# A change to a kernel

A Trainium2 kernel in Tile for eight cores. Each change is traced through the code before it is run; then its result is given, and at the end why.

## The inputs

From the reference program:

~~~python
kernel_name = 'mk_macaron_d1_jaxref_r8_359144'
~~~

The reference program's inputs, by name, type and shape, before any split over the cores:

~~~text
L0_attn_x: bfloat16 [2, 1024, 128]
L0_attn_Wq: bfloat16 [16, 128, 64]
L0_attn_Wk: bfloat16 [16, 128, 64]
L0_attn_Wv: bfloat16 [16, 128, 64]
L0_attn_Wo: bfloat16 [1024, 128]
L0_attn_gamma: bfloat16 [128]
L0_attn_beta: bfloat16 [128]
L0_ffn_shared_w1: bfloat16 [512, 128]
L0_ffn_shared_b1: bfloat16 [512]
L0_ffn_shared_w2: bfloat16 [128, 512]
L0_ffn_shared_b2: bfloat16 [128]
L0_ffn_router_w: bfloat16 [8, 128]
L0_ffn_router_b: bfloat16 [8]
L0_ffn_spec_w1: bfloat16 [8, 512, 128]
L0_ffn_spec_b1: bfloat16 [8, 512]
L0_ffn_spec_w2: bfloat16 [8, 128, 512]
L0_ffn_spec_b2: bfloat16 [8, 128]
~~~

## The kernel

This version passes the check below.

~~~python
from contextlib import ExitStack
from concourse import mybir, bass
F32 = mybir.dt.float32
BF = mybir.dt.bfloat16
U32 = mybir.dt.uint32
AF = mybir.ActivationFunctionType
OP = mybir.AluOpType
ENG = mybir.EngineType
GROUPS = [list(range(8))]
ALL = ("core_a", "core_b", "hbm")
def input_shard_spec():
    return {
        "L0_attn_x": (None, ALL, None),
        "L0_attn_Wq": (ALL, None, None),
        "L0_attn_Wk": (ALL, None, None),
        "L0_attn_Wv": (ALL, None, None),
        "L0_attn_Wo": (ALL, None),
    }
def kernel(tc, ins, outs):
    nc = tc.nc
    PS = bass.MemoryType.PSUM
    with (
        tc.tile_pool(name="const", bufs=1) as cp,
        tc.tile_pool(name="hbuf", bufs=7) as hp,
        tc.tile_pool(name="pbuf", bufs=4) as pp,
        tc.tile_pool(name="ps", bufs=2, space=PS) as ps_s,
        tc.tile_pool(name="pw", bufs=2, space=PS) as ps_w,
        tc.tile_pool(name="po", bufs=2, space=PS) as ps_o,
        tc.manual_schedule(engines={ENG.PE, ENG.Activation, ENG.DVE, ENG.Pool, ENG.SP}),
    ):
        Kernel(nc, tc, ins, outs, cp, hp, pp, ps_s, ps_w, ps_o).run()
class Kernel:
    def __init__(self, nc, tc, ins, outs, cp, hp, pp, ps_s, ps_w, ps_o):
        self.nc, self.tc, self.ins, self.out = nc, tc, ins, outs[0]
        self.cp, self.hp, self.pp, self.ps_s, self.ps_w, self.ps_o = cp, hp, pp, ps_s, ps_w, ps_o
        self.uid = 0
    def T(self, shape, dt, name):
        self.uid += 1
        return self.cp.tile(shape, dt, name=f"{name}_{self.uid}")
    def loads(self):
        nc, ins, T = self.nc, self.ins, self.T
        self.x0 = T([128, 2, 128], BF, "x0")
        nc.sync.dma_start(out=self.x0[:], in_=ins["L0_attn_x"].rearrange("b p d -> p b d"))
        w1_e, w2_e = ins["L0_ffn_spec_w1"], ins["L0_ffn_spec_w2"]
        self.w1raw, self.w2 = [None] * 9, [None] * 9
        def tr1(lo, hi):
            t = T([128, (hi - lo) * 512], BF, "w1T")
            nc.sync.dma_start_transpose(out=t[:], in_=w1_e[lo - 1 : hi - 1].rearrange("e f d -> (e f) d"))
            for e in range(lo, hi):
                self.w1raw[e] = t[:, (e - lo) * 512 : (e - lo + 1) * 512]
        def tr2(lo, hi):
            t = T([128, 4, (hi - lo) * 128], BF, "w2T")
            nc.sync.dma_start_transpose(out=t[:], in_=w2_e[lo - 1 : hi - 1].rearrange("e d f -> (e d) f"))
            for e in range(lo, hi):
                self.w2[e] = t[:, :, (e - lo) * 128 : (e - lo + 1) * 128]
        self.w1p = T([128, 9, 512], BF, "w1p")
        self.rw = T([8, 128], BF, "rw")
        self.rb = T([8, 1], BF, "rb")
        self.zero = T([128, 512], BF, "zero")
        nc.vector.memset(self.zero[:], 0.0)
        self.b2 = T([128, 128], BF, "b2")
        nc.vector.memset(self.b2[:], 0.0)
        tr1(1, 3)
        tr1(3, 5)
        nc.scalar.dma_start(out=self.rw[:], in_=ins["L0_ffn_router_w"][:, :])
        nc.scalar.dma_start(out=self.rb[:], in_=ins["L0_ffn_router_b"].rearrange("(e o) -> e o", o=1))
        tr1(5, 7)
        tr1(7, 9)
        tr2(1, 5)
        tr2(5, 7)
        tr2(7, 9)
        self.w1n, self.w2n = T([128, 4, 128], BF, "w1n"), T([128, 512], BF, "w2n")
        self.w2[0] = T([128, 4, 128], BF, "w2s")
        self.wq, self.wk, self.wv = (T([128, 2, 64], BF, n) for n in ("wq", "wk", "wv"))
        self.wo = T([128, 128], BF, "wo")
        nc.sync.dma_start(out=self.wq[:], in_=ins["L0_attn_Wq"].rearrange("h d e -> d h e"))
        nc.sync.dma_start(out=self.wk[:], in_=ins["L0_attn_Wk"].rearrange("h d e -> d h e"))
        nc.sync.dma_start(out=self.wv[:], in_=ins["L0_attn_Wv"].rearrange("h d e -> d h e"))
        nc.sync.dma_start(out=self.wo[:], in_=ins["L0_attn_Wo"][:, :])
        self.gam, self.bet = T([128, 128], BF, "gam"), T([128, 128], BF, "bet")
        nc.sync.dma_start(out=self.gam[:], in_=ins["L0_attn_gamma"].rearrange("(o d) -> o d", o=1).to_broadcast([128, 128]))
        nc.sync.dma_start(out=self.bet[:], in_=ins["L0_attn_beta"].rearrange("(o d) -> o d", o=1).to_broadcast([128, 128]))
    def consts(self):
        nc, ins, T = self.nc, self.ins, self.T
        self.ident = T([128, 128], BF, "ident")
        nc.vector.memset(self.ident[:], 0.0)
        self.amat = T([128, 128], BF, "amat")
        nc.vector.memset(self.amat[:], 0.0)
        self.mhalf = T([128, 2], F32, "mhalf")
        nc.vector.memset(self.mhalf[:], -0.5)
        self.vaug = [T([128, 8, 2, 65], BF, f"vaug{b}") for b in range(2)]
        self.xnb = [T([128, 128], BF, f"xnb{b}") for b in range(2)]
        self.combp = [T([128, 128], BF, f"combp{b}") for b in range(2)]
        for b in range(2):
            nc.vector.memset(self.xnb[b][:, 127:128], 1.0)
            nc.vector.memset(self.combp[b][:], 0.0)
            nc.vector.memset(self.combp[b][:, 8:9], 1.0)
        i = self.ident[:]
        a = self.amat[:]
        nc.gpsimd.affine_select(out=a, in_=a, pattern=[[0, 128]], compare_op=OP.not_equal, fill=-1.0, base=-127, channel_multiplier=1)
        nc.gpsimd.affine_select(out=a, in_=a, pattern=[[-1, 128]], compare_op=OP.not_equal, fill=1.0, base=0, channel_multiplier=1)
        nc.gpsimd.affine_select(out=i, in_=i, pattern=[[-1, 128]], compare_op=OP.not_equal, fill=1.0, base=0, channel_multiplier=1)
        self.tri = T([128, 128], BF, "tri")
        nc.vector.memset(self.tri[:], 0.0)
        nc.gpsimd.affine_select(out=self.tri[:], in_=self.tri[:], pattern=[[1, 128]], compare_op=OP.is_ge, fill=-1e30, base=0, channel_multiplier=-1)
        nc.gpsimd.dma_start(out=self.w1p[127:128, 0, :], in_=ins["L0_ffn_shared_b1"].rearrange("(o f) -> o f", o=1))
        nc.gpsimd.dma_start(out=self.w1p[127:128, 1:9, :], in_=ins["L0_ffn_spec_b1"].rearrange("(o e) f -> o e f", o=1))
        self.negi = T([128, 128], BF, "negi")
        nc.vector.memset(self.negi[:], 0.0)
        self.iota8 = T([128, 2, 2, 8], F32, "iota8")
        for b in range(2):
            nc.vector.memset(self.vaug[b][:, :, :, 64:65], 1.0)
        nc.vector.memset(self.osend[0][:, 128:130], 0.0)
        self.rhl = T([8, 2, 128], BF, "rhl")
        nc.vector.memset(self.rhl[:, 1, 127:128], 0.0)
        warm = T([128, 1], F32, "warm")
        nc.scalar.activation(warm[:], self.mhalf[:, 0:1], AF.Gelu_apprx_tanh)
    def late_consts(self):
        nc, ins = self.nc, self.ins
        nc.gpsimd.dma_start(out=self.w1n[:], in_=ins["L0_ffn_shared_w1"].rearrange("(p c) d -> p c d", c=4))
        nc.gpsimd.dma_start(out=self.w2n[:], in_=ins["L0_ffn_shared_w2"][:, :])
        n = self.negi[:]
        nc.gpsimd.affine_select(out=n, in_=n, pattern=[[-1, 128]], compare_op=OP.not_equal, fill=-1.0, base=0, channel_multiplier=1)
        nc.gpsimd.iota(self.iota8[:], pattern=[[0, 4], [1, 8]], base=0, channel_multiplier=0, allow_small_or_imprecise_dtypes=True)
        nc.gpsimd.dma_start(out=self.b2[0:8, :], in_=ins["L0_ffn_spec_b2"][:, :])
        nc.gpsimd.dma_start(out=self.b2[8:9, :], in_=ins["L0_ffn_shared_b2"].rearrange("(o d) -> o d", o=1))
    def prep_shared(self, on_act):
        nc = self.nc
        pw = self.ps_w.tile([128, 512], F32, name="pw", tag="w")
        for c in range(4):
            out = pw[0:127, :].rearrange("d (p c) -> d c p", c=4)[:, c, :]
            nc.tensor.matmul(out, lhsT=self.w1n[:, c, 0:127], rhs=self.ident[:], start=True, stop=False)
            nc.tensor.matmul(out, lhsT=self.w1n[:, c, 127:128].to_broadcast([128, 127]), rhs=self.negi[:], start=False, stop=True)
        (nc.scalar.copy if on_act else nc.vector.tensor_copy)(self.w1p[0:127, 0, :], pw[0:127, :])
    def prep_shared2(self, on_act):
        nc = self.nc
        pt = self.ps_w.tile([128, 4, 128], BF, name="pt4", tag="w")
        for c in range(4):
            nc.tensor.transpose(pt[:, c, :], self.w2n[:, c * 128 : (c + 1) * 128], self.ident[:])
        (nc.scalar.copy if on_act else nc.vector.tensor_copy)(self.w2[0][:], pt[:])
    def router(self):
        nc = self.nc
        nc.scalar.copy(self.rhl[:, 0, 0:127], self.rw[:, 0:127])
        nc.scalar.copy(self.rhl[:, 0, 127:128], self.rb[:])
        nc.scalar.mul(self.rhl[:, 1, 0:127], self.rw[:, 127:128].to_broadcast([8, 127]), -1.0)
    def router_T(self):
        nc, T, rhl = self.nc, self.T, self.rhl
        prt = self.ps_w.tile([128, 2, 8], BF, name="prt", tag="w")
        for k in range(2):
            nc.tensor.transpose(prt[:, k, :], rhl[:, k, :], self.ident[0:8, 0:8])
        self.rT = T([128, 2, 8], BF, "rT")
        nc.vector.tensor_copy(self.rT[:], prt[:])
    def rstd(self, srcs, eps):
        nc, T = self.nc, self.T
        n = len(srcs)
        mv = T([128, n, 2], F32, "mv")
        for i, s in enumerate(srcs):
            st = T([128, 6], F32, "st")
            nc.vector.bn_stats(st[:], s)
            nc.vector.bn_aggr(mv[:, i, :], st[:])
        return self.rs(mv, n, eps)
    def rs(self, mv, n, eps):
        nc, T = self.nc, self.T
        rs = T([128, n], F32, "rs")
        ve = T([128, n], F32, "ve")
        nc.vector.tensor_scalar_add(ve[:], mv[:, :, 1], eps)
        nc.gpsimd.tensor_tensor(rs[:], ve[:], self.mhalf[:, 0:n], op=OP.pow)
        return [(mv[:, i, 0:1], rs[:, i : i + 1]) for i in range(n)]
    def normal(self, out, src, m):
        self.nc.vector.tensor_scalar(out, src, m[0], m[1], op0=OP.subtract, op1=OP.mult)
    def transposed(self, src, out):
        pt = self.ps_w.tile([128, 128], BF, name="pt", tag="w")
        self.nc.tensor.transpose(pt[:], src, self.ident[:])
        self.nc.vector.tensor_copy(out, pt[:])
    def logits(self, xnT, n, between=None, tag="w"):
        nc, T = self.nc, self.T
        pl = (self.ps_s if tag == "s" else self.ps_w).tile([128, n, 8], F32, name="pl", tag=tag)
        m8 = T([128, n, 8], F32, "m8")
        for i in range(n):
            for k in range(2):
                nc.tensor.matmul(pl[:, i, :], lhsT=xnT[i][:], rhs=self.rT[:, k, :], start=(k == 0), stop=(k == 1))
        lg = T([128, n, 8], F32, "lg")
        nc.vector.tensor_copy(lg[:], pl[:])
        if between:
            between()
        for i in range(n):
            nc.vector.max(m8[:, i, :], lg[:, i, :])
        df = T([128, n], F32, "df")
        nc.vector.tensor_tensor(df[:], m8[:, :, 0], m8[:, :, 1], op=OP.subtract)
        return lg, m8, df
    def top2(self, lg, m8, df, n, between=None):
        nc, T = self.nc, self.T
        th, ix = T([128, n], F32, "th"), T([128, n, 8], U32, "ix")
        nc.scalar.activation(th[:], df[:], AF.Tanh, scale=0.5)
        for i in range(n):
            nc.vector.max_index(ix[:, i, :], m8[:, i, :], lg[:, i, :])
        if between:
            between()
        ixf = T([128, n, 2], F32, "ixf")
        nc.vector.tensor_copy(ixf[:], ix[:, :, 0:2])
        eq = T([128, n, 2, 8], F32, "eq")
        wide = ixf[:].rearrange("p n (k o) -> p n k o", o=1).to_broadcast([128, n, 2, 8])
        nc.vector.tensor_tensor(eq[:], self.iota8[:, 0:n], wide, op=OP.is_equal)
        return th, eq
    def gate_weights(self, th, eq, n, halves, rows=True):
        nc, T = self.nc, self.T
        gw = T([128, n, 2], F32, "gw")
        nc.vector.tensor_scalar(gw[:, :, 0], th[:], 0.25, 0.25, op0=OP.mult, op1=OP.add)
        nc.vector.tensor_scalar(gw[:, :, 1], th[:], -0.25, 0.25, op0=OP.mult, op1=OP.add)
        wide = gw[:].rearrange("p n (k o) -> p n k o", o=1).to_broadcast([128, n, 2, 8])
        nc.vector.tensor_tensor(eq[:], eq[:], wide, op=OP.mult)
        return self.gate_rows(self.gate_sum(eq, n), halves) if rows else None
    def gate_sum(self, eq, n):
        comb = self.T([128, n, 8], F32, "comb")
        self.nc.vector.tensor_tensor(comb[:], eq[:, :, 0, :], eq[:, :, 1, :], op=OP.add)
        return comb
    def gate_rows(self, comb, halves):
        nc = self.nc
        for i, b in enumerate(halves):
            nc.vector.tensor_copy(self.combp[b][:, 0:8], comb[:, i, :])
        return {b: comb[:, i, :] for i, b in enumerate(halves)}
    def gate_transposes(self, halves):
        nc = self.nc
        out = {}
        for b in halves:
            cT = self.T([128, 128], BF, "cT")
            self.transposed(self.combp[b][:], cT[:])
            out[b] = cT
        return out
    def warm(self, n, tag="s"):
        if n:
            pz = {"s": self.ps_s, "w": self.ps_w, "o": self.ps_o}[tag].tile([128, 512], F32, name="pz", tag=tag)
            for _ in range(n):
                self.nc.tensor.matmul(pz[:], lhsT=self.zero[:, 0:128], rhs=self.zero[:], start=True, stop=True)
    def prep(self, e, on_act, tag="w"):
        nc = self.nc
        pw = (self.ps_w if tag == "w" else self.ps_o).tile([128, 512], F32, name="pw", tag=tag)
        nc.tensor.matmul(pw[:], lhsT=self.amat[:], rhs=self.w1raw[e], start=True, stop=True)
        if on_act:
            nc.scalar.copy(self.w1p[0:127, e, :], pw[0:127, :])
        else:
            nc.vector.tensor_copy(self.w1p[0:127, e, :], pw[0:127, :])
    def up(self, es, xnT, n):
        ph = self.ps_s.tile([128, 4 * len(es), n], F32, name="ph", tag="s")
        for k, e in enumerate(es):
            for c in range(4):
                self.nc.tensor.matmul(ph[:, 4 * k + c, :], lhsT=self.w1p[:, e, c * 128 : (c + 1) * 128], rhs=xnT, start=True, stop=True)
        return ph
    def gelu(self, ph, es, n):
        hb = self.hp.tile([128, 4 * len(es), n], BF, name="hb", tag="h")
        self.nc.scalar.activation(hb[:], ph[:], AF.Gelu_apprx_tanh)
        return hb
    def down(self, hb, es, b, cT, tag="o"):
        nc = self.nc
        py = (self.ps_w if tag == "w" else self.ps_o).tile([128, len(es), 128], F32, name="py", tag=tag)
        for k, e in enumerate(es):
            for c in range(4):
                nc.tensor.matmul(py[:, k, :], lhsT=hb[:, 4 * k + c, :], rhs=self.w2[e][:, c, :], start=(c == 0), stop=(c == 3 and e > 0))
            if e == 0:
                nc.tensor.matmul(py[:, k, :], lhsT=cT[b][:], rhs=self.b2[:], start=False, stop=True)
        return py
    def add_up(self, py, es, b, comb, src, acc, last, join=8):
        nc = self.nc
        for k, e in enumerate(es):
            if e == 0:
                nc.vector.scalar_tensor_tensor(last, py[:, k, :], 0.5, acc[0], op0=OP.mult, op1=OP.add)
                continue
            gate, a = comb[b][:, e - 1 : e], acc[0 if e == join + 2 else 1 - e % 2]
            if e == 2:
                nc.vector.tensor_scalar(a, py[:, k, :], gate, None, op0=OP.mult)
            else:
                nc.vector.scalar_tensor_tensor(a, py[:, k, :], gate, src if e == 1 else a, op0=OP.mult, op1=OP.add)
            if e == join:
                nc.vector.tensor_tensor(acc[0], acc[0], acc[1], op=OP.add)
    def ffn1(self, open_collective):
        T, es = self.T, self.EXPERTS
        src = {b: self.x0[:, b, :] for b in range(2)}
        xnT = [T([128, 128], BF, "xnT1") for _ in range(2)]
        up = lambda b, k: self.up(es[k], xnT[b][:], 128)
        self.warm(6)
        ms = [self.rstd([src[b]], 1e-5)[0] for b in range(2)]
        self.late_consts()
        self.router()
        h, cT, py = {}, {}, {}
        def up1(b, k):
            h[b, k] = self.gelu(up(b, k), es[k], 128)
        self.normal(self.xnb[0][:, 0:127], src[0][:, 0:127], ms[0])
        self.prep(1, True)
        self.prep(2, True, "o")
        self.router_T()
        self.normal(self.xnb[1][:, 0:127], src[1][:, 0:127], ms[1])
        self.transposed(self.xnb[0][:], xnT[0][:])
        self.prep(3, False, "o")
        up1(0, 0)
        self.transposed(self.xnb[1][:], xnT[1][:])
        self.prep(4, False)
        lm = self.logits(xnT, 2, lambda: self.prep(5, True, "o"))
        self.prep(6, False)
        up1(0, 1)
        self.prep(7, True, "o")
        self.prep(8, False)
        ph02 = up(0, 2)
        te = self.top2(*lm, 2)
        h[0, 2] = self.gelu(ph02, es[2], 128)
        comb = self.gate_weights(*te, 2, [0, 1])
        self.nc.gpsimd.tensor_scalar(self.b2[0:8, :], self.b2[0:8, :], 2.0, None, op0=OP.mult)
        self.cc = open_collective()
        acc = T([128, 2, 128], F32, "x1")
        acc2 = T([128, 2, 128], F32, "x1e")
        self.x1 = {b: acc[:, b, :] for b in range(2)}
        def mm(b, k):
            py[b, k] = self.down(h[b, k], es[k], b, cT)
        def add(b, k):
            self.add_up(py[b, k], es[k], b, comb, src[b], (self.x1[b], acc2[:, b, :]), self.x1[b])
        up1(0, 3)
        self.prep_shared(False)
        mm(0, 0)
        add(0, 0)
        up1(1, 0)
        self.prep_shared2(False)
        mm(0, 1)
        add(0, 1)
        up1(0, 4)
        mm(0, 2)
        add(0, 2)
        cT.update(self.gate_transposes([0, 1]))
        mm(0, 3)
        add(0, 3)
        up1(1, 1)
        mm(0, 4)
        add(0, 4)
        up1(1, 2)
        m = self.rstd([self.x1[0]], 1e-5)[0]
        mm(1, 0)
        add(1, 0)
        up1(1, 3)
        self.ln2(0, m)
        mm(1, 1)
        self.ln2_send(0)
        up1(1, 4)
        self.load_table(AF.Exp)
        add(1, 1)
        for k in (2, 3, 4):
            mm(1, k)
            add(1, k)
        self.warm(1)
    def load_table(self, func):
        self.nc.scalar.activation(self.T([128, 1], F32, "tab")[:], self.mhalf[:, 0:1], func)
    def ln2(self, b, m):
        self.xn2[b] = self.T([128, 128], BF, "xn2")
        self.normal(self.xn2[b][:], self.x1[b], m)
    def ln2_send(self, b):
        s = self.T([128, 128], BF, "xsend")
        self.transposed(self.xn2[b][:], s[:])
        n = self.cc.remote_dma_broadcast_einops(self.xa[b][:], s[:], remote_sem=self.cc.sems[b], repeat="R p f -> S p R f")
        self.cc.wait_inc(self.cc.sems[b], n, acquire=[self.xa[b][:]])
    def qkv(self, b, half, what, on_act=False, tag="w"):
        nc = self.nc
        xT = self.xa[b][:].rearrange("p r t -> p (r t)")
        sl = slice(half * 512, (half + 1) * 512)
        copy = nc.scalar.copy if on_act else nc.vector.tensor_copy
        pool = self.ps_w if tag == "w" else self.ps_o
        if what != "v":
            w, out = (self.wq, self.qT[b]) if what == "q" else (self.wk, self.kT[b])
            pq = pool.tile([128, 4, 128], F32, name="pq", tag=tag)
            nc.tensor.matmul(pq[:], lhsT=w[:].rearrange("p h e -> p (h e)"), rhs=xT[:, sl], start=True, stop=True)
            for lo, hi in ((0, 2), (2, 4)) if (b, half, what) == (0, 0, "k") else ((0, 4),):
                copy(out[:, half * 4 + lo : half * 4 + hi, :], pq[:, lo:hi, :])
        else:
            pv = pool.tile([128, 4, 128], F32, name="pv", tag=tag)
            for i in range(4):
                t0 = half * 4 + i
                nc.tensor.matmul(pv[:, i, :], lhsT=xT[:, t0 * 128 : (t0 + 1) * 128], rhs=self.wv[:].rearrange("p h e -> p (h e)"), start=True, stop=True)
            copy(self.vaug[b][:, half * 4 : half * 4 + 4, :, 0:64], pv[:].rearrange("p i (h e) -> p i h e", h=2))
    def scores(self, b, u, on_pe):
        nc = self.nc
        s = self.ps_s.tile([128, 2, 4, 128], F32, name="s", tag="s")
        for k, (j, i) in enumerate(u):
            last = not (on_pe and i == j)
            for h in range(2):
                hs = slice(h * 64, (h + 1) * 64)
                nc.tensor.matmul(s[:, h, k, :], lhsT=self.kT[b][hs, i, :], rhs=self.qT[b][hs, j, :], start=True, stop=last)
            if not last:
                for h in range(2):
                    nc.tensor.matmul(s[:, h, k, :], lhsT=self.ident[:], rhs=self.tri[:], start=False, stop=True)
        return s
    def probs(self, u, s, on_pe):
        nc = self.nc
        p = self.pp.tile([128, 2, 4, 128], BF, name="p", tag="P")
        nc.scalar.activation(p[:], s[:], AF.Exp, scale=0.125)
        for k, (j, i) in enumerate(u):
            if i == j and not on_pe:
                d = p[:, :, k, :]
                nc.gpsimd.affine_select(out=d, in_=d, pattern=[[0, 2], [1, 128]], compare_op=OP.is_ge, fill=0.0, base=0, channel_multiplier=-1)
        return p
    def av(self, b, u, p):
        nc, done = self.nc, []
        for k, (j, i) in enumerate(u):
            g = self.group(b, j)
            if (b, g) not in self.o:
                self.o[b, g] = self.ps_o.tile([128, len(g), 2, 65], F32, name="o", tag="o")
            for h in range(2):
                first, last = (g[0], 0, 0) == (j, i, h), (g[-1], g[-1], 1) == (j, i, h)
                nc.tensor.matmul(self.o[b, g][:, j - g[0], h, :], lhsT=p[:, h, k, :], rhs=self.vaug[b][:, i, h, :], start=first, stop=last)
            if last:
                done.append(g)
        return done
    def group(self, b, j):
        return (j,) if b == 1 and j >= 6 else (j - j % 2, j - j % 2 + 1)
    def norm(self, b, g):
        nc, o, n = self.nc, self.o.pop((b, g)), len(g)
        rz = self.rz[:, b, g[0] : g[0] + n]
        nc.vector.reciprocal(rz, o[:, :, :, 64])
        ob = self.T([128, n, 2, 64], BF, "ob")
        nc.vector.tensor_tensor(ob[:], o[:, :, :, 0:64], rz.rearrange("p a (h o) -> p a h o", o=1).to_broadcast([128, n, 2, 64]), op=OP.mult)
        return ob
    def turn(self, g, ob, on_act=False):
        nc, n = self.nc, len(g)
        pt = self.ps_w.tile([128, n, 128], BF, name="pto", tag="w")
        for k in range(n):
            nc.tensor.transpose(pt[:, k, :], ob[:, k].rearrange("p h e -> p (h e)"), self.ident[:])
        oT = self.T([128, n, 128], BF, "oT")
        (nc.scalar.copy if on_act else nc.vector.tensor_copy)(oT[:], pt[:])
        return oT
    def project(self, b, g, oT, on_act=False):
        nc, n = self.nc, len(g)
        py = self.ps_w.tile([128, n, 128], F32, name="pyo", tag="w")
        for k in range(n):
            nc.tensor.matmul(py[:, k, :], lhsT=oT[:, k, :], rhs=self.wo[:], start=True, stop=True)
        (nc.scalar.copy if on_act else nc.vector.tensor_copy)(self.ysend[b][:, g[0] : g[0] + n, :], py[:])
    def send_y(self, b):
        n = self.cc.remote_dma_broadcast_einops(self.yr[b][:], self.ysend[b][:], remote_sem=self.cc.sems[2 + b], rearrange="R P S F -> S P R F")
        self.cc.wait_inc(self.cc.sems[2 + b], n, acquire=[self.yr[b][:]])
    UNITS = [[(j, i) for j in range(8) for i in range(j + 1)][k : k + 4] for k in range(0, 36, 4)]
    def attention(self, fillers, pe_masks):
        units = [(b, u) for b in range(2) for u in self.UNITS]
        n = len(units)
        self.o = {}
        S = {0: self.scores(*units[0], False)}
        P = {}
        later = []
        behind = 0
        for i in range(n - 1):
            P[i] = self.probs(units[i][1], S[i], i >= pe_masks)
            S[i + 1] = self.scores(*units[i + 1], i + 1 >= pe_masks)
            for due in [x for x in later if x[0] <= i]:
                due[1]()
                later.remove(due)
            for f in fillers.get(i, []):
                f()
            while behind < n - 3 and behind + (1 if behind >= pe_masks - 1 else 2) <= i:
                b, u = units[behind]
                for g in self.av(b, u, P[behind]):
                    self.after_group(b, g, i, later)
                behind += 1
        p = self.probs(units[n - 1][1], S[n - 1], True)
        assert behind == n - 3 and len(later) == 1 and units[n - 1][0] == 1
        P[n - 1] = p
        return later[0][1], [lambda k=k: self.av(1, units[k][1], P[k]) for k in range(n - 3, n)]
    def after_group(self, b, g, i, later):
        cell = {}
        ob = self.norm(b, g)
        def one():
            cell["oT"] = self.turn(g, ob)
        def two():
            self.project(b, g, cell["oT"], b == 1 and g[0] == 4)
        soon = g[0] == 6 or b == 1 and g[0] >= 4
        later += [(i + 1 if soon else i + 2, one), (i + 2 if soon else i + 3, two)]
    def ysum(self, b, tag="w"):
        nc = self.nc
        py = (self.ps_s if tag == "s" else self.ps_w).tile([128, 128], F32, name="pys", tag=tag)
        nc.tensor.matmul(py[:], lhsT=self.ident[:], rhs=self.xn2[b][:], start=True, stop=False)
        for r in range(8):
            nc.tensor.matmul(py[:], lhsT=self.ident[:], rhs=self.yr[b][:, r, :], start=False, stop=(r == 7))
        return py
    def ln3_start(self, y):
        self.mv3 = self.T([128, 1, 2], F32, "mv")
        st = self.T([128, 6], F32, "st")
        self.nc.vector.bn_stats(st[:], y[:])
        self.nc.vector.bn_aggr(self.mv3[:, 0, :], st[:])
    def ln3(self, b, y):
        nc, T = self.nc, self.T
        (self.m3,) = self.rs(self.mv3, 1, 1e-3)
        self.yn = T([128, 128], F32, "yn")
        nc.vector.scalar_tensor_tensor(self.yn[:], y[:], self.m3[0], self.gam[:], op0=OP.subtract, op1=OP.mult)
    def ln3_end(self, b):
        nc, T = self.nc, self.T
        self.x2[b] = T([128, 128], F32, "x2")
        nc.vector.scalar_tensor_tensor(self.x2[b][:], self.yn[:], self.m3[1], self.x1b[b][:], op0=OP.mult, op1=OP.add)
    def ln4_start(self, b, between=None):
        self.mv4 = self.T([128, 1, 2], F32, "mv")
        st = self.T([128, 6], F32, "st")
        self.nc.vector.bn_stats(st[:], self.x2[b][:])
        if between:
            between()
        self.nc.vector.bn_aggr(self.mv4[:, 0, :], st[:])
    def ln4(self, b):
        (self.m4,) = self.rs(self.mv4, 1, 1e-5)
    def ln4_end(self, b):
        self.normal(self.xnb[b][:, 0:127], self.x2[b][:, 0:127], self.m4)
    def ln4_T(self, b):
        self.xnT2[b] = self.T([128, 128], BF, "xnT2")
        self.transposed(self.xnb[b][:], self.xnT2[b][:])
    def in_range(self):
        nc, T = self.nc, self.T
        rz = self.rz[:].rearrange("p b j h -> p (b j h)")
        c, e = T([128, 32], F32, "c"), T([128, 32], F32, "e")
        nc.vector.tensor_scalar(c[:], rz, 1e-20, 1e20, op0=OP.max, op1=OP.min)
        nc.vector.tensor_tensor(e[:], c[:], rz, op=OP.is_equal)
        nc.vector.tensor_reduce(self.osend[0][:, 128:129], e[:], axis=mybir.AxisListType.X, op=OP.min)
    def all_in_range(self):
        nc, T = self.nc, self.T
        f = T([128, 1], BF, "f")
        nc.vector.tensor_reduce(f[:], self.orec[0][:, :, 128], axis=mybir.AxisListType.X, op=OP.min)
        pf = self.ps_w.tile([1, 1], F32, name="pf", tag="w")
        nc.tensor.matmul(pf[:], lhsT=f[:], rhs=self.combp[0][:, 8:9], start=True, stop=True)
        cnt = T([1, 1], mybir.dt.int32, "cnt")
        nc.vector.tensor_copy(cnt[:], pf[:])
        return cnt
    def guarded_attention(self, b, amask):
        nc, T = self.nc, self.T
        for j in range(8):
            g = (j,)
            o = self.o[b, g] = self.ps_o.tile([128, 1, 2, 65], F32, name="o", tag="o")
            for h in range(2):
                hs = slice(h * 64, (h + 1) * 64)
                s = self.ps_s.tile([128, 8, 128], F32, name="s", tag="s")
                for i in range(0, j + 1, 4):
                    k = min(i + 4, j + 1)
                    nc.tensor.matmul(s[:, i:k, :], lhsT=self.qT[b][hs, j, :], rhs=self.kT[b][hs, i:k, :], start=True, stop=True)
                nc.vector.tensor_tensor(s[:, j, :], s[:, j, :], amask[:], op=OP.add)
                m = self.hp.tile([128, 2], F32, name="m", tag="m")
                nc.vector.tensor_reduce(m[:, 0:1], s[:, 0 : j + 1, :], axis=mybir.AxisListType.XY, op=OP.max)
                nc.vector.tensor_scalar(m[:, 1:2], m[:, 0:1], -0.125, None, op0=OP.mult)
                p = self.pp.tile([128, 8, 128], BF, name="pg", tag="P")
                nc.scalar.activation(p[:, 0 : j + 1, :], s[:, 0 : j + 1, :], AF.Exp, scale=0.125, bias=m[:, 1:2])
                pt = self.ps_w.tile([128, 8, 128], BF, name="ptg", tag="w")
                for i in range(j + 1):
                    nc.tensor.transpose(pt[:, i, :], p[:, i, :], self.ident[:])
                pT = self.pp.tile([128, 8, 128], BF, name="pTg", tag="P")
                nc.vector.tensor_copy(pT[:, 0 : j + 1, :], pt[:, 0 : j + 1, :])
                for i in range(j + 1):
                    nc.tensor.matmul(o[:, 0, h, :], lhsT=pT[:, i, :], rhs=self.vaug[b][:, i, h, :], start=(h == 0 and i == 0), stop=(h == 1 and i == j))
            self.project(b, g, self.turn(g, self.norm(b, g)))
    def again(self, shared):
        nc, tc = self.nc, self.tc
        amask = self.T([128, 128], F32, "amask")
        nc.gpsimd.memset(amask[:], 0.0)
        nc.gpsimd.affine_select(out=amask[:], in_=amask[:], pattern=[[-1, 128]], compare_op=OP.is_ge, fill=-3e38, base=0, channel_multiplier=1)
        for b in range(2):
            self.guarded_attention(b, amask)
        with tc.collective(replica_groups=GROUPS, shared_outs=shared, sems=6) as self.cc:
            for b in range(2):
                self.send_y(b)
            for b in range(2):
                y = self.ysum(b)
                self.ln3_start(y)
                self.ln3(b, y)
                self.ln3_end(b)
                self.ln4_start(b)
                self.ln4(b)
                self.ln4_end(b)
                self.ln4_T(b)
                self.gates(b)
                self.ffn2(b, {k: self.up(self.EXPERTS[k], self.xnT2[b][:], 128) for k in range(2)}, {}, {})
                self.finish(b)
    def finish(self, b):
        nc, osend = self.nc, self.osend[b]
        pattern = "R p f -> S p R f" if b == 0 else "R (q t) f -> S q R t f"
        n = self.cc.remote_dma_broadcast_einops(self.orec[b][:], osend[:], remote_sem=self.cc.sems[4 + b], repeat=pattern, sizes=None if b == 0 else {"t": 2})
        self.cc.wait_inc(self.cc.sems[4 + b], n, acquire=[self.orec[b][:]])
        if b == 0:
            nc.sync.dma_start(out=self.out[0].rearrange("(r p) d -> p r d", p=128), in_=self.orec[0][:, :, 0:128])
        else:
            nc.sync.dma_start(out=self.out[1].rearrange("(r q t) d -> q r (t d)", q=64, t=2), in_=self.orec[1][:].rearrange("q r t d -> q r (t d)"))
    def gates_start(self, b):
        self.de = self.top2(*self.logits([self.xnT2[b]], 1), 1)
    def gates_end(self, b):
        self.comb[b] = self.gate_weights(*self.de, 1, [b])[b]
    def gates(self, b):
        self.gates_start(b)
        self.gates_end(b)
    def ffn2(self, b, ph, mid, post):
        acc, es = [self.T([128, 128], F32, "x3")[:] for _ in range(2)], self.EXPERTS
        cT, hb = {}, {}
        for k in range(5):
            if k not in hb:
                hb[k] = self.gelu(ph[k], es[k], 128)
            if k + 2 < 5:
                ph[k + 2] = self.up(es[k + 2], self.xnT2[b][:], 128)
            if k == 2 and mid:
                for i in (3, 4):
                    hb[i] = self.gelu(ph[i], es[i], 128)
            if k == 1:
                cT = self.gate_transposes([b])
            py = self.down(hb[k], es[k], b, cT)
            for f in mid.get(k, []):
                f()
            self.add_up(py, es[k], b, self.comb, self.x2[b][:], acc, self.osend[b][:, 0:128])
            for f in post.get(k, []):
                f()
    def tail(self, up):
        E, x2 = self.EXPERTS, self.x2
        ph, hb, py, cT, ix = {}, {}, {}, {}, {}
        acc = [[self.T([128, 128], F32, "x3")[:] for _ in range(2)] for _ in range(2)]
        def U(b, k):
            ph[b, k] = up(b, k)
        def G(b, k):
            hb[b, k] = self.gelu(ph[b, k], E[k], 128)
        def D(b, k):
            py[b, k] = self.down(hb[b, k], E[k], b, cT, "w" if (5 * b + k) % 3 == 2 else "o")
        def A(b, k, *which):
            for w in which or range(len(E[k])):
                self.add_up(py[b, k][:, w : w + 1, :], E[k][w : w + 1], b, self.comb, x2[b][:], acc[b], self.osend[b][:, 0:128], 6)
        def cT_(b):
            cT.update(self.gate_transposes([b]))
        lm = self.logits([self.xnT2[0]], 1)
        U(0, 0)
        y = self.ysum(1)
        U(0, 1)
        G(0, 0)
        de = self.top2(*lm, 1)
        self.ln3_start(y)
        self.ln3(1, y)
        self.gate_weights(*de, 1, [0], False)
        G(0, 1)
        self.ln3_end(1)
        rows = self.gate_sum(de[1], 1)
        self.ln4_start(1, lambda: self.comb.update(self.gate_rows(rows, [0])))
        self.ln4(1)
        U(0, 2)
        D(0, 0)
        G(0, 2)
        U(0, 3)
        cT_(0)
        A(0, 0)
        D(0, 1)
        G(0, 3)
        self.ln4_end(1)
        U(0, 4)
        D(0, 2)
        G(0, 4)
        A(0, 1)
        self.ln4_T(1)
        D(0, 3)
        lm = self.logits([self.xnT2[1]], 1, lambda: A(0, 2, 0), "s")
        U(1, 0)
        G(1, 0)
        D(0, 4)
        U(1, 1)
        de = self.top2(*lm, 1, lambda: A(0, 2, 1))
        self.gate_weights(*de, 1, [1], False)
        G(1, 1)
        A(0, 3, 0)
        self.comb.update(self.gate_rows(self.gate_sum(de[1], 1), [1]))
        A(0, 3, 1)
        A(0, 4)
        self.finish(0)
        U(1, 2)
        G(1, 2)
        D(1, 0)
        U(1, 3)
        A(1, 0)
        G(1, 3)
        D(1, 1)
        U(1, 4)
        cT_(1)
        G(1, 4)
        A(1, 1)
        for k in (2, 3, 4):
            D(1, k)
            A(1, k)
    EXPERTS = ([1, 2], [3, 4], [5, 6], [7, 8], [0])
    def run(self):
        T, tc = self.T, self.tc
        two = lambda shape, dt, name: [T(shape, dt, name + str(b)) for b in range(2)]
        self.xn2, self.x1b, self.x2, self.xnT2, self.comb = ({} for _ in range(5))
        self.xa, self.yr, self.orec, self.ysend = (two([128, 8, 128], BF, n) for n in ("xa", "yr", "orec", "ysend"))
        self.orec[1] = T([64, 8, 2, 128], BF, "orec1")
        self.orec[0] = T([128, 8, 130], BF, "orec0")
        self.qT, self.kT = two([128, 8, 128], BF, "qT"), two([128, 8, 128], BF, "kT")
        self.rz = T([128, 2, 8, 2], F32, "rz")
        self.osend = [T([128, 130], BF, "osend0"), T([128, 128], BF, "osend1")]
        self.loads()
        self.consts()
        shared = [t[:] for t in self.xa + self.yr + self.orec]
        with ExitStack() as stack:
            self.ffn1(lambda: stack.enter_context(tc.collective(replica_groups=GROUPS, shared_outs=shared, sems=6)))
            self.qkv(0, 0, "k")
            self.qkv(0, 0, "q", True)
            self.qkv(0, 0, "v", False, "o")
            self.qkv(0, 1, "q", True, "o")
            m1 = self.rstd([self.x1[1]], 1e-5)[0]
            Q = lambda b, half, w: (lambda: self.qkv(b, half, w))
            st = {}
            def l2():
                self.ln2(1, m1)
            def l2s():
                self.ln2_send(1)
                for b in range(2):
                    self.x1b[b] = T([128, 128], F32, "x1b")
                    self.nc.gpsimd.tensor_tensor(self.x1b[b][:], self.x1[b], self.bet[:], op=OP.add)
            up = lambda b, k: self.up(self.EXPERTS[k], self.xnT2[b][:], 128)
            rest = self.attention(
                {
                    0: [Q(0, 1, "k"), l2, lambda: self.warm(1, "o")],
                    1: [l2s, Q(0, 1, "v"), lambda: self.warm(1, "o")],
                    5: [Q(1, 0, "q")],
                    6: [Q(1, 0, "k")],
                    7: [Q(1, 0, "v")],
                    8: [Q(1, 1, "q")],
                    9: [Q(1, 1, "k")],
                    10: [Q(1, 1, "v")],
                    12: [lambda: self.send_y(0)],
                    16: [lambda: st.update(y=self.ysum(0, "s"))],
                },
                15,
            )
            wo45, avs = rest
            avs[0]()
            ob6 = self.norm(1, (6,))
            avs[1]()
            avs[2]()
            self.ln3_start(st["y"])
            ob7 = self.norm(1, (7,))
            oT6 = self.turn((6,), ob6, True)
            wo45()
            self.warm(1)
            self.ln3(0, st["y"])
            oT7 = self.turn((7,), ob7)
            self.project(1, (6,), oT6, True)
            self.load_table(AF.Gelu_apprx_tanh)
            self.ln3_end(0)
            self.warm(1)
            self.project(1, (7,), oT7)
            self.send_y(1)
            self.ln4_start(0)
            self.ln4(0)
            self.warm(4)
            self.in_range()
            self.ln4_end(0)
            self.ln4_T(0)
            self.tail(up)
            st["n"] = self.all_in_range()
            self.finish(1)
        n = self.nc.values_load(st["n"][0:1, 0:1], min_val=0, max_val=128)
        with tc.If(n < 128):
            self.again(shared)
~~~

## The check

Each version is built for the chip and then run in the instruction-level simulator with its race detector on. The run must end, and the outputs must be finite and agree with the reference within bounds. A version can fail by a data race, a semaphore race, a deadlock, NaN or inf, wrong values, a read of memory that it has not written, or a refusal by the build. The simulator fills memory that was never written with NaN and refuses most reads of bytes that still belong to an earlier tile. Tile gives a tile its slot at its first write; tiles of one tag take their slots in the order in which the code first writes them, while other ready work may be reordered; a deadlock over slots is found when the kernel is built.

## Change 1, to the kernel above

~~~diff
--- before.py
+++ after.py
@@ -107,7 +107,7 @@
         nc.gpsimd.dma_start(out=self.w1p[127:128, 1:9, :], in_=ins["L0_ffn_spec_b1"].rearrange("(o e) f -> o e f", o=1))
         self.negi = T([128, 128], BF, "negi")
         nc.vector.memset(self.negi[:], 0.0)
-        self.iota8 = T([128, 2, 2, 8], F32, "iota8")
+        self.iota8 = T([128, 2, 2, 8], U32, "iota8")
         for b in range(2):
             nc.vector.memset(self.vaug[b][:, :, :, 64:65], 1.0)
         nc.vector.memset(self.osend[0][:, 128:130], 0.0)
@@ -121,7 +121,7 @@
         nc.gpsimd.dma_start(out=self.w2n[:], in_=ins["L0_ffn_shared_w2"][:, :])
         n = self.negi[:]
         nc.gpsimd.affine_select(out=n, in_=n, pattern=[[-1, 128]], compare_op=OP.not_equal, fill=-1.0, base=0, channel_multiplier=1)
-        nc.gpsimd.iota(self.iota8[:], pattern=[[0, 4], [1, 8]], base=0, channel_multiplier=0, allow_small_or_imprecise_dtypes=True)
+        nc.gpsimd.iota(self.iota8[:], pattern=[[0, 4], [1, 8]], base=0, channel_multiplier=0)
         nc.gpsimd.dma_start(out=self.b2[0:8, :], in_=ins["L0_ffn_spec_b2"][:, :])
         nc.gpsimd.dma_start(out=self.b2[8:9, :], in_=ins["L0_ffn_shared_b2"].rearrange("(o d) -> o d", o=1))
     def prep_shared(self, on_act):
@@ -196,10 +196,8 @@
             nc.vector.max_index(ix[:, i, :], m8[:, i, :], lg[:, i, :])
         if between:
             between()
-        ixf = T([128, n, 2], F32, "ixf")
-        nc.vector.tensor_copy(ixf[:], ix[:, :, 0:2])
         eq = T([128, n, 2, 8], F32, "eq")
-        wide = ixf[:].rearrange("p n (k o) -> p n k o", o=1).to_broadcast([128, n, 2, 8])
+        wide = ix[:, :, 0:2].rearrange("p n (k o) -> p n k o", o=1).to_broadcast([128, n, 2, 8])
         nc.vector.tensor_tensor(eq[:], self.iota8[:, 0:n], wide, op=OP.is_equal)
         return th, eq
     def gate_weights(self, th, eq, n, halves, rows=True):
@@ -217,7 +215,7 @@
     def gate_rows(self, comb, halves):
         nc = self.nc
         for i, b in enumerate(halves):
-            nc.vector.tensor_copy(self.combp[b][:, 0:8], comb[:, i, :])
+            nc.gpsimd.tensor_copy(self.combp[b][:, 0:8], comb[:, i, :])
         return {b: comb[:, i, :] for i, b in enumerate(halves)}
     def gate_transposes(self, halves):
         nc = self.nc
@@ -259,18 +257,16 @@
             if e == 0:
                 nc.tensor.matmul(py[:, k, :], lhsT=cT[b][:], rhs=self.b2[:], start=False, stop=True)
         return py
-    def add_up(self, py, es, b, comb, src, acc, last, join=8):
+    def add_up(self, py, es, b, comb, src, acc, last):
         nc = self.nc
         for k, e in enumerate(es):
-            if e == 0:
-                nc.vector.scalar_tensor_tensor(last, py[:, k, :], 0.5, acc[0], op0=OP.mult, op1=OP.add)
-                continue
-            gate, a = comb[b][:, e - 1 : e], acc[0 if e == join + 2 else 1 - e % 2]
+            py_e, a = py[:, k, :], acc[e in (2, 4, 6)]
             if e == 2:
-                nc.vector.tensor_scalar(a, py[:, k, :], gate, None, op0=OP.mult)
+                nc.vector.tensor_scalar(a, py_e, comb[b][:, 1:2], None, op0=OP.mult)
             else:
-                nc.vector.scalar_tensor_tensor(a, py[:, k, :], gate, src if e == 1 else a, op0=OP.mult, op1=OP.add)
-            if e == join:
+                gate = comb[b][:, e - 1 : e] if e else 0.5
+                nc.vector.scalar_tensor_tensor(last if e == 8 else a, py_e, gate, src if e == 1 else a, op0=OP.mult, op1=OP.add)
+            if e == 6:
                 nc.vector.tensor_tensor(acc[0], acc[0], acc[1], op=OP.add)
     def ffn1(self, open_collective):
         T, es = self.T, self.EXPERTS
@@ -611,7 +607,7 @@
             py[b, k] = self.down(hb[b, k], E[k], b, cT, "w" if (5 * b + k) % 3 == 2 else "o")
         def A(b, k, *which):
             for w in which or range(len(E[k])):
-                self.add_up(py[b, k][:, w : w + 1, :], E[k][w : w + 1], b, self.comb, x2[b][:], acc[b], self.osend[b][:, 0:128], 6)
+                self.add_up(py[b, k][:, w : w + 1, :], E[k][w : w + 1], b, self.comb, x2[b][:], acc[b], self.osend[b][:, 0:128])
         def cT_(b):
             cT.update(self.gate_transposes([b]))
         lm = self.logits([self.xnT2[0]], 1)
@@ -664,13 +660,13 @@
         G(1, 3)
         D(1, 1)
         U(1, 4)
+        A(1, 1)
         cT_(1)
         G(1, 4)
-        A(1, 1)
         for k in (2, 3, 4):
             D(1, k)
             A(1, k)
-    EXPERTS = ([1, 2], [3, 4], [5, 6], [7, 8], [0])
+    EXPERTS = ([1, 2], [3, 4], [5, 6], [0, 7], [8])
     def run(self):
         T, tc = self.T, self.tc
         two = lambda shape, dt, name: [T(shape, dt, name + str(b)) for b in range(2)]
~~~

### Trace

1. Hunks in order.
   - `consts`: `iota8` goes from F32 to U32, still [128,2,2,8].
   - `late_consts`: the iota loses its imprecise-dtype flag.
   - `top2`: `ixf` and its copy go, and `wide` is now a broadcast view of `ix[:, :, 0:2]` (U32).
   - `gate_rows`: the copy into `combp[b][:, 0:8]` moves from `nc.vector` to `nc.gpsimd`.
   - `add_up`: the `join` argument goes, the accumulator index becomes `e in (2, 4, 6)`, `last` is written at e == 8, and the join comes at e == 6.
   - `tail`: `A` drops its last argument, and `A(1, 1)` moves ahead of `cT_(1)`.
   - `EXPERTS`: the last two groups become `[0, 7], [8]`. This touches every `up`, `gelu`, `down` and `add_up` of k = 3 and k = 4, hence `w1p[:, 0, :]`, `w2[0]`, `b2`, `cT`, tags "s", "h", "o" and "w".

2. Compare on U32. `max_index` writes `ix` [128,n,8] U32 before the compare, and iota writes all 32 elements per partition of `iota8` in `late_consts`, which `ffn1` calls before `top2`. Values are 0..7. Does the comparison lose anything? The Trainium skill says the Vector engine computes in fp32 internally, converting integer operands, exact below 2^24. Both inputs share U32, `eq` stays F32, and the shapes are [128,n,2,8] on all sides. The result is 1.0 or 0.0 as before.

3. `gate_rows` on GPSIMD. Source `comb` is an SBUF tile from `cp`, and the destination `combp` is SBUF, so no PSUM operand reaches that engine. The reader is the transpose in `gate_transposes`. Tile sees both tiles' accesses, so the cross-engine wait is generated. Column 8 of `combp` is a separate memset in `consts` and is not touched. In `tail` the copy for half 0 is issued inside `ln4_start`, ahead of the `pow` of `rs`, on the same queue; the `pow` does not feed the copy, and no cycle forms.

4. `add_up`, arithmetic by hand with the new order 1,2,3,4,5,6,0,7,8.
   - e=1: acc[0] = py*gate + src. e=2: acc[1] = py*gate.
   - e=3, 5 go to acc[0]; e=4, 6 go to acc[1]; after e=6, acc[0] += acc[1].
   - e=0: index False gives acc[0]; gate 0.5, in1 = acc[0]. `comb` is not indexed for e=0, as the conditional expression skips it.
   - e=7: acc[0] again.
   - e=8: output is `last`, in1 is a = acc[0].
   Is any expert dropped or doubled? Nine terms plus src, each once. In `ffn1`, `last` is `self.x1[b]`, the same as acc[0], so it is an in-place update. In `tail` and `ffn2`, `last` is `osend`. The sum is complete.

5. `tail` slices. `A(0, 3, 0)` takes E[3][0:1] = [0] with py slice 0, and `A(0, 3, 1)` takes [7] with slice 1; `A(0, 2, 1)` (expert 6, the join) comes before both. `A(0, 4)` takes [8] and writes `osend[0]` before `finish(0)`. For b=1 the loop over 2, 3, 4 ends with expert 8. `A(1, 1)` reads py[1,1], made by `D(1, 1)` two lines earlier, and the gates of half 1, updated before `finish(0)`; this order holds.

6. `down` for [0,7]. The slot is [128,2,128] F32 = 1 KiB, one bank. Expert 0: c=0 starts, c=3 does not stop, then `cT[b]` times `b2` stops; only then does expert 7 start. The groups run one after another in disjoint columns, so expert 7's start clearing the bank's bits harms no open group. The b2 matmul now runs at k=3, so is `cT[b]` there? In `ffn1`, `cT.update(self.gate_transposes([0, 1]))` stands before `mm(0, 3)`. In `tail`, `cT_(0)` stands before `D(0, 3)` and `cT_(1)` before the loop that reaches `D(1, 3)`. In `ffn2` it is made at k == 1. Each use follows its key.

7. `up` for [0,7]. The tile is [128,8,128] F32 = 4 KiB, as [7,8] was; [8] alone is 2 KiB, as [0] was. Tag use is unchanged. What remains is when `w1p[:, 0, :]` and `w2[0]` are filled.
   - Writers of `w1p[:, 0, :]`: the `nc.gpsimd.dma_start` on `self.w1p[127:128, 0, :]` in `consts` (partition 127 only), and the copy `(self.w1p[0:127, 0, :], pw[0:127, :])` in `prep_shared`. The `prep(e, ...)` calls run with e = 1..8 and write only `w1p[0:127, e, :]`. No memset covers `w1p`.
   - The first reader used to be `up1(0, 4)`, which stands after `self.prep_shared(False)`.

8. Is the new first reader still after that copy? The lines of `ffn1` run:
   `up1(0, 3)`
   `self.prep_shared(False)`
   `mm(0, 0)`
   ...
   The diff leaves these lines unmoved. `up1(0, 3)` calls `up(0, 3)`, so `es[3]` is [0, 7], and for k=0, e=0 the loop issues four matmuls with `lhsT=self.w1p[:, 0, c * 128 : (c + 1) * 128]`, c = 0..3, over all 128 partitions. At that point partitions 0..126 of expert 0's 512 columns have no writer.

9. Could scheduling move the copy ahead? `tc.manual_schedule` names PE, Activation, DVE, Pool and SP. Even if reordering were allowed, a read written in the code before a write gives a write-after-read edge: the copy of `prep_shared` must wait for these matmuls, never the reverse. `w1p` is a `cp` tile with its own name and bufs=1, so no earlier fill supplies the bytes. The read is of 127 x 512 never-written bf16 values, on every schedule.

10. What follows from it: those values are the NaN fill, the product with `xnT[0]` fills ph columns 0..3, and GELU carries it into hb, then x1[0] through `add_up` at e = 0. The defect itself is the unwritten read; NaN is its consequence.

11. Remaining places. `w2[0]` is filled by `prep_shared2(False)`, before `mm(0, 1)`, and first read at `mm(0, 3)`. `up1(1, 3)` stands after `prep_shared`, so half 1 reads filled weights. Second-layer calls come much later. Only `up1(0, 3)` is wrong.

12. Weighing: the integer compare, the GPSIMD copy, the accumulator order and the moved `A(1, 1)` hold. The regrouping pulls the shared expert one step forward while its weights are still prepared after `up1(0, 3)`. That fault is certain and comes first in the run. The forecast is a failure by a read of never-written memory in `w1p[0:127, 0, :]`; if the simulator only lets the fill flow on, the same fault would show as NaN.

Verdict before the run: it reads memory that it has not written, or goes out of bounds (chance of passing: 3 in 100).

### Result

The version read memory that it had not written, or went out of bounds.

~~~text
concourse.bass_interp.WorkerFailure: Worker process crashed during simulation: 1 (exit code 1), 2 (exit code 1), 3 (exit code 1), 4 (exit code 1), 5 (exit code 1), 6 (exit code 1), 7 (exit code 1), 8 (exit code 1)
Worker 1 raised RuntimeError: Attempt to read data for sbuf tensor w1p_19_133 (id: 22) accessed memory that's partially uninitialized
(The other workers' errors are in this exception's `raised`, and on stderr.)
~~~

## Trying a fix

Step 8 of the trace found this fault: the partially uninitialized `w1p_19_133` is `self.w1p`, which `up1(0, 3)` reads for expert 0 under the new `EXPERTS`. A repair can place the copy of `prep_shared(False)` ahead of that call; every later reader then follows too.

~~~diff
--- before.py
+++ after.py
@@ -309,6 +309,6 @@
         def add(b, k):
             self.add_up(py[b, k], es[k], b, comb, src[b], (self.x1[b], acc2[:, b, :]), self.x1[b])
+        self.prep_shared(False)
         up1(0, 3)
-        self.prep_shared(False)
         mm(0, 0)
         add(0, 0)
~~~

The swap puts the writer of `w1p[0:127, 0, :]` before its first reader, and the DMA of row 127 stands in `consts`. `prep_shared` takes tag "w" and `up1` takes tags "s" and "h", so the order within each tag stays. The copy waits only for DVE work that needs no `h[0, 3]`, so no cycle forms. `w2[0]` and `cT[0]` precede `mm(0, 3)`. What remains is a second fault in the compare or Pool copy that the first one hid. Chance of passing: 92 in 100.

The patched version passed the check.

The run confirms that the copy into `w1p[0:127, 0, :]` now precedes its first reader, though not on a chip. The patch cures the fault and keeps the whole change. The call could also stand right after `self.prep(8, False)` (not run). The forecast's "waits only for DVE work" is false: the copy also waits for `prep_shared`'s matmuls, which read `w1n` and `negi`.

## Why change 1 failed

The deciding rule comes from code order: Tile keeps a write that stands after a read behind that read, so the copy in `prep_shared` could not supply a call written before it.

In the kernel before the change the same two lines stood in this order, but group 3 was `[7, 8]`, filled by `prep(7, ...)` and `prep(8, ...)`; expert 0 came at `up1(0, 4)`, after the copy.

A chip would be harmed: the matmuls would take whatever SBUF held as shared-expert weights and carry it into `x1[0]` (not run).

The trace in hindsight. Steps 7, 8 and 9 decided the case and hold. The error settles the alternative in step 12: the checker stopped at the read, before any NaN could show. "Partially" fits step 7, with partition 127 written and 127 partitions unwritten. The U32 compare, the Pool copy and the moved `A(1, 1)` remain in the patched version, so the check accepts them there together. The order 1 to 6, 0, 7, 8 of step 4 ran to the end in `ffn1` and in the second layer.

To carry over. When a shared list of work groups is reordered, check in every function that indexes it that each group's prepared buffers are written before the call that now reads them.
